# A change to a kernel

A Trainium2 kernel in Tile for eight cores. Each change is traced through the code before it is run; then its result is given, and at the end why.

## The inputs

From the reference program:

~~~python
kernel_name = 'mk_macaron_d1_jaxref_r8_72aaf0'
_drawn_inputs = setup_float32
def setup_float32(seed: int=0):
    np.random.seed(seed)
    _w = jnp.asarray
    def _L0_attn_setup():
        import jax, jax.numpy as jnp
        import numpy as np
        N_HEADS = 16
        ROPE_BASE = 10000.0
        def _rope(x):
            B, L, H, Dh = x.shape
            half = Dh // 2
            inv_freq = 1.0 / ROPE_BASE ** (jnp.arange(0, half, dtype=jnp.float32) / half)
            ang = jnp.arange(L, dtype=jnp.float32)[:, None] * inv_freq[None, :]
            cos = jnp.concatenate([jnp.cos(ang), jnp.cos(ang)], axis=-1).astype(x.dtype)
            sin = jnp.concatenate([jnp.sin(ang), jnp.sin(ang)], axis=-1).astype(x.dtype)
            cos = cos[None, :, None, :]
            sin = sin[None, :, None, :]
            x1, x2 = (x[..., :half], x[..., half:])
            rot = jnp.concatenate([-x2, x1], axis=-1)
            return x * cos + rot * sin
        key = jax.random.key(0)
        k1, k2, k3 = jax.random.split(key, 3)
        B, L, D = (2, 256, 128)
        x = jax.random.normal(k1, (B, L, D), dtype=jnp.float32)
        w_qkv = jax.random.normal(k2, (3 * D, D), dtype=jnp.float32) * D ** (-0.5)
        w_out = jax.random.normal(k3, (D, D), dtype=jnp.float32) * D ** (-0.5)
        return {'x': x, 'w_qkv': w_qkv, 'w_out': w_out}
    _L0_attn_in = _L0_attn_setup()
    def _L0_ffn_setup():
        import jax, jax.numpy as jnp
        import numpy as np
        B, S, D, E, F = (2, 256, 128, 14, 256)
        key = jax.random.key(0)
        k = jax.random.split(key, 4)
        h = jax.random.normal(k[0], (B, S, D), dtype=jnp.float32)
        router_w = jax.random.normal(k[1], (D, E), dtype=jnp.float32) * 0.02
        w1 = jax.random.uniform(k[2], (E, D, F), dtype=jnp.float32, minval=-1.0, maxval=1.0) * float(np.sqrt(6.0 / D))
        w2 = jax.random.uniform(k[3], (E, F, D), dtype=jnp.float32, minval=-1.0, maxval=1.0) * float(np.sqrt(6.0 / F))
        b1 = jnp.zeros((E, F), dtype=jnp.float32)
        b2 = jnp.zeros((E, D), dtype=jnp.float32)
        return {'h': h, 'router_w': router_w, 'w1': w1, 'b1': b1, 'w2': w2, 'b2': b2}
    _L0_ffn_in = _L0_ffn_setup()
    _d = {'L0_attn_x': _L0_attn_in['x'], 'L0_attn_w_qkv': _L0_attn_in['w_qkv'], 'L0_attn_w_out': _L0_attn_in['w_out'], 'L0_ffn_router_w': _L0_ffn_in['router_w'], 'L0_ffn_w1': _L0_ffn_in['w1'], 'L0_ffn_b1': _L0_ffn_in['b1'], 'L0_ffn_w2': _L0_ffn_in['w2'], 'L0_ffn_b2': _L0_ffn_in['b2']}
    _x0 = _d['L0_attn_x']
    _d['L0_attn_x'] = jax.random.normal(jax.random.fold_in(jax.random.key(0), 1), (4, 1024, 128), dtype=_x0.dtype)
    del _x0
    return _d
def setup_float32(seed=0):
    import zlib
    import numpy as np
    out = dict(_drawn_inputs(seed))
    spreads = {'L0_ffn_b1': (0.0, 0.711), 'L0_ffn_b2': (0.0, 0.684)}
    factors = {}
    for name, (base, spread) in spreads.items():
        noise = np.random.default_rng([zlib.crc32(name.encode()), seed]).standard_normal(out[name].shape)
        drawn = base * np.exp(spread * noise) if base else spread * noise
        out[name] = jnp.asarray(drawn.astype(out[name].dtype))
    for name, factor in factors.items():
        out[name] = (out[name] * factor).astype(out[name].dtype)
    return out
def setup_inputs():
    return {k: jnp.asarray(v).astype(jnp.bfloat16) for k, v in setup_float32(0).items()}
~~~

## The kernel

This version passes the check below.

~~~python
from functools import partial
import numpy as np
import ml_dtypes
import concourse.tile as tile
from concourse import mybir
import concourse.bass as bass
from concourse.libnrt import (
    PhysicalAddress,
    get_dma_mask_from_physical,
    logical_to_physical_core_id,
)
BF = mybir.dt.bfloat16
F32 = mybir.dt.float32
U32 = mybir.dt.uint32
AF = mybir.ActivationFunctionType
OP = mybir.AluOpType
ENG = mybir.EngineType
NE = 14
SCALE = 8.0 ** -0.5
def input_shard_spec():
    return {"L0_attn_x": (("core_a", "core_b"), "hbm", None)}
def _tables():
    p = np.arange(128)
    d = p % 8
    inv = 1.0 / 10000.0 ** (np.arange(4, dtype=np.float32) / 4.0)
    ang = np.arange(1024, dtype=np.float32)[:, None] * inv[None, :].astype(np.float32)
    perm = (4 * np.arange(128)[None, :] + np.arange(4)[:, None]).reshape(-1)
    perm = np.concatenate([perm, 512 + perm])
    c, s = np.cos(ang)[perm], np.sin(ang)[perm]
    cos = c[:, d % 4].T
    sin = s[:, d % 4].T
    tab = np.zeros((2, 128, 1024), np.float32)
    for h in range(2):
        tab[h, :, :512] = cos[:, h * 512 : h * 512 + 512]
        tab[h, :, 512:] = sin[:, h * 512 : h * 512 + 512]
    cf = np.zeros((128, 176), np.float32)
    cf[:, :14] = np.arange(14)[None, :]
    cf[:, 160:] = p[:, None] // 8 == np.arange(16)[None, :]
    cf[:, 18:22] = -0.5
    cf[:, 22] = np.e
    cf[:, 32:160] = np.eye(128)
    cb = np.eye(128).astype(np.float32)
    sel = np.zeros((NE, NE, 128), np.float32)
    for e in range(NE):
        sel[e, e, :] = 1.0
    bf = ml_dtypes.bfloat16
    blob = np.concatenate([cf.view(bf), cb.astype(bf)], axis=1)
    return tab.astype(bf), blob, sel.astype(bf)
def kernel(tc, ins, outs):
    nc = tc.nc
    x_in, out = ins["L0_attn_x"], outs[0]
    tab_np, cb_np, sel_np = _tables()
    tab_d = nc.inline_tensor(tab_np, name="rope_tab")
    cb_d = nc.inline_tensor(cb_np, name="const_bf16")
    sel_d = nc.inline_tensor(sel_np, name="const_sel")
    pid = nc.sync.partition_id()
    with (
        tc.sbuf_pool(name="const", bufs=1) as cp,
        tc.sbuf_pool(name="work", bufs=2) as wp,
        tc.sbuf_pool(name="probs", bufs=6) as prp,
        tc.psum_pool(name="ps", bufs=1) as pp,
    ):
        x0 = cp.tile([128, 4, 128], BF, name="x0")
        nc.sync.dma_start(out=x0[:], in_=x_in[0].rearrange("(p t) d -> p t d", t=4))
        cblob = cp.tile([128, 480], BF, name="cblob")
        nc.scalar.dma_start(out=cblob[:], in_=cb_d[:, :])
        w1 = cp.tile([128, NE, 256], BF, name="w1")
        nc.sync.dma_start(out=w1[:], in_=ins["L0_ffn_w1"][:, :, :].rearrange("e d f -> d e f"))
        rw = cp.tile([128, NE], BF, name="rw")
        nc.scalar.dma_start(out=rw[:], in_=ins["L0_ffn_router_w"][:, :])
        sel = cp.tile([NE, NE, 128], BF, name="sel")
        nc.scalar.dma_start(out=sel[:], in_=sel_d[:, :, :])
        bias = cp.tile([NE, 384], BF, name="bias")
        wq = cp.tile([128, 4, 128], BF, name="wq")
        nc.scalar.dma_start(
            out=wq[:, :3], in_=ins["L0_attn_w_qkv"][:, :].rearrange("(c p) d -> p c d", p=128)
        )
        nc.scalar.dma_start(out=wq[:, 3], in_=ins["L0_attn_w_out"][:, :])
        w2 = cp.tile([128, NE, 2, 128], BF, name="w2")
        nc.sync.dma_start(
            out=w2[:], in_=ins["L0_ffn_w2"][:, :, :].rearrange("e (p c) d -> p e c d", c=2)
        )
        tab = cp.tile([128, 1024], BF, name="tab")
        nc.sync.dma_start(
            out=tab[:], in_=tab_d[bass.ds(pid % 2, 1), :, :].rearrange("o p f -> p (o f)")
        )
        cf = cblob[:, :352].bitcast(F32)
        ident = cblob[:, 352:]
        identf = cf[:, 32:160]
        iota = cf[:, :NE]
        neghalf = cf[:, 18:22]
        w1v = w1[:].rearrange("d e (f c) -> d e c f", c=2)
        b1v = bias[:, :256].rearrange("e (f c) -> e c f", c=2)
        b2v = bias[:, 256:]
        warm = cp.tile([128, 512], BF, name="warm")
        nc.vector.memset(warm[:], 0.0)
        def keep_warm(k, tag="acc"):
            pz = pp.tile([128, 512], F32, tag=tag, name="pz")
            for _ in range(k):
                nc.tensor.matmul(pz[:], warm[:, :128], warm[:], start=True, stop=True)
        vaug = cp.tile([128, 8, 4, 4, 32], BF, name="vaug")
        vflat = vaug[:].rearrange("p k i (w jj) c -> p k (i w) jj c", jj=2)
        nc.gpsimd.memset(vaug[:, :4], 0.0)
        nc.vector.memset(vaug[:, 4:], 0.0)
        nc.gpsimd.dma_start(out=bias[:, :256], in_=ins["L0_ffn_b1"][:, :])
        nc.gpsimd.dma_start(out=bias[:, 256:], in_=ins["L0_ffn_b2"][:, :])
        wT = cp.tile([128, 6, 128], BF, name="wT")
        def prep_weights():
            pw = pp.tile([128, 4, 128], BF, tag="o", name="pw")
            for c in range(4):
                nc.tensor.transpose(pw[:, c], wq[:, c], ident)
            nc.scalar.copy(wT[:, :4], pw[:])
            for c in range(2):
                src = wT[:, c].rearrange("p (h t u) -> p h t u", t=2, u=4)
                dst = wT[:, 4 + c].rearrange("p (h t u) -> p h t u", t=2, u=4)
                nc.gpsimd.tensor_scalar(dst[:, :, 0], src[:, :, 1], -1.0, 1.0, op0=OP.mult, op1=OP.mult)
                nc.gpsimd.tensor_copy(dst[:, :, 1], src[:, :, 0])
        relaxed = [False]
        busy = set()
        def layernorm(xs, T):
            st = wp.tile([128, T, 6], F32, tag=f"st{T}", name="st")
            mv = wp.tile([128, T, 2], F32, tag=f"mv{T}", name="mv")
            for t in range(T):
                nc.vector.bn_stats(st[:, t], xs[:, t])
            for t in range(T):
                nc.vector.bn_aggr(mv[:, t], st[:, t])
            ve = wp.tile([128, T], F32, tag=f"ve{T}", name="ve")
            nc.vector.tensor_scalar(ve[:], mv[:, :, 1], 1e-5, None, op0=OP.add)
            rs = wp.tile([128, T], F32, tag=f"rs{T}", name="rs")
            nc.gpsimd.tensor_tensor(rs[:], ve[:], neghalf[:, :T], op=OP.pow)
            yield
            if relaxed[0]:
                yield
            h = wp.tile([128, T, 128], BF, tag=f"h{T}", name="h")
            for t in range(T):
                nc.vector.tensor_scalar(
                    h[:, t], xs[:, t], mv[:, t, 0:1], rs[:, t : t + 1], op0=OP.subtract, op1=OP.mult
                )
            return h
        def transposed(h, T, key):
            ps = pp.tile([128, T, 128], BF, tag="m", name="psT")
            for t in range(T):
                nc.tensor.transpose(ps[:, t], h[:, t], ident)
            hT = wp.tile([128, T * 128], BF, tag=f"hT{key}", name="hT", bufs=4)
            nc.vector.tensor_copy(hT[:], ps[:].rearrange("p t n -> p (t n)"))
            return hT
        def front(xs, T, use_act):
            n = T * 128
            h = yield from layernorm(xs, T)
            yield
            hT = transposed(h, T, f"f{T}")
            yield
            lg = pp.tile([128, T, 16], F32, tag="m", name="lg")
            for t in range(T):
                nc.tensor.matmul(lg[:, t, :NE], hT[:, t * 128 : t * 128 + 128], rw[:], start=True, stop=True)
            ls = wp.tile([128, T, NE], F32, tag=f"ls{T}", name="ls")
            nc.vector.tensor_copy(ls[:], lg[:, :, :NE])
            mx = wp.tile([128, T, 8], F32, tag=f"mx{T}", name="mx")
            ix = wp.tile([128, T, 8], U32, tag=f"ix{T}", name="ix")
            oh = wp.tile([128, T, NE], BF, tag=f"oh{T}", name="oh")
            for t in range(T):
                nc.vector.max(mx[:, t], ls[:, t])
            for t in range(T):
                nc.vector.max_index(ix[:, t], mx[:, t], ls[:, t])
            ixf = wp.tile([128, T], F32, tag=f"ixf{T}", name="ixf")
            nc.vector.tensor_copy(ixf[:], ix[:, :, 0])
            for t in range(T):
                nc.vector.tensor_scalar(oh[:, t], iota, ixf[:, t : t + 1], None, op0=OP.is_equal)
            yield
            if relaxed[0]:
                yield
            po = pp.tile([NE, n], BF, tag="m", name="po")
            for t in range(T):
                nc.tensor.transpose(po[:, t * 128 : t * 128 + 128], oh[:, t], ident)
            ohT = wp.tile([NE, n], BF, tag=f"ohT{T}", name="ohT", bufs=4)
            nc.vector.tensor_copy(ohT[:], po[:])
            yield
            sh = wp.tile([128, T, NE], F32, tag=f"sh{T}", name="sh")
            nc.gpsimd.tensor_tensor(
                sh[:], ls[:], mx[:, :, 0:1].to_broadcast([128, T, NE]), op=OP.subtract
            )
            ex = wp.tile([128, T, NE], F32, tag=f"ex{T}", name="ex", bufs=4)
            if use_act:
                nc.scalar.activation(ex[:], sh[:], AF.Exp)
            else:
                nc.gpsimd.tensor_tensor(
                    ex[:], cf[:, 22:23].unsqueeze(1).to_broadcast([128, T, NE]), sh[:], op=OP.pow
                )
            return hT[:], ohT[:], ex
        def gate(ex, T):
            sm = wp.tile([128, T], F32, tag=f"sm{T}", name="sm")
            nc.vector.reduce_sum(sm[:], ex[:], axis=mybir.AxisListType.X)
            gw = wp.tile([128, T], F32, tag=f"gw{T}", name="gw")
            nc.vector.reciprocal(gw[:], sm[:])
            nc.vector.tensor_scalar(gw[:], gw[:], 0.5, None, op0=OP.mult)
            return gw
        def masks_by_dma(M, ohT, T):
            n = T * 128
            dr = tc.dram_tile([NE, n], BF)
            nc.sync.dma_start(out=dr[:, :], in_=ohT)
            nc.sync.dma_start(out=M, in_=dr.unsqueeze(0).to_broadcast([128, NE, n]))
        def hidden(T, tag):
            busy.add(tag)
            return pp.tile([128, 2, T * 128], F32, tag=tag, name="hid")
        def masks(T):
            return wp.tile([128, NE, T * 128], BF, tag=f"M{T}", name="M")
        def moe_up(T, hT, ohT, M, hid, per, lead=2, by_pe=False):
            n = T * 128
            xm = wp.tile([128, NE, n], BF, tag=f"xm{T}", name="xm")
            chunks = [range(e0, min(e0 + per, NE)) for e0 in range(0, NE, per)]
            def prepare(es):
                ee = slice(es[0], es[-1] + 1)
                if by_pe:
                    pm = pp.tile([128, per, n], F32, tag="S", name="pm", bufs=2)
                    for e in es:
                        nc.tensor.matmul(pm[:, e - es[0]], sel[:, e], ohT, start=True, stop=True)
                    nc.scalar.copy(M[:, ee], pm[:, : len(es)])
                nc.vector.tensor_tensor(
                    xm[:, ee], M[:, ee], hT.unsqueeze(1).to_broadcast([128, len(es), n]), op=OP.mult
                )
            def up(es):
                for e in es:
                    for c in range(2):
                        nc.tensor.matmul(
                            hid[:, c], w1v[:, e, c], xm[:, e], start=(e == 0 and c == 0), stop=False,
                            skip_group_check=True,
                        )
            fill = by_pe and T == 2
            for k in range(min(lead, len(chunks))):
                prepare(chunks[k])
                if fill:
                    keep_warm(2 + 2 * k)
                    yield
            for k in range(len(chunks)):
                yield 1
                if k + lead < len(chunks):
                    prepare(chunks[k + lead])
                up(chunks[k])
            yield
            for c in range(2):
                nc.tensor.matmul(hid[:, c], b1v[:, c], ohT, start=False, stop=(c == 1), skip_group_check=True)
        def moe_gelu(hid, T):
            g = wp.tile([128, 2, T * 128], BF, tag=f"g{T}", name="g")
            nc.scalar.activation(g[:], hid[:], AF.Gelu)
            busy.discard("hid")
            return g
        def moe_down(xs, T, res, ohTs, exs, M, g, on_act):
            n = T * 128
            per = T // len(ohTs)
            def bias2():
                for u, ohT in enumerate(ohTs):
                    s = slice(u * per * 128, (u + 1) * per * 128)
                    a = (ohT, b2v) if T == 1 else (b2v, ohT)
                    nc.tensor.matmul(po2[:, s], *a, start=False, stop=True, skip_group_check=True)
            def gates():
                gs = [gate(ex, per) for ex in exs]
                return [gs[t // per][:, t % per : t % per + 1] for t in range(T)]
            gm = wp.tile([128, NE, 2, n], BF, tag=f"gm{T}", name="gm")
            po2 = pp.tile([128, n], F32, tag="o", name="po2")
            busy.add("o")
            step = 2 if T == 2 else 4
            chunks = [range(e0, min(e0 + step, NE)) for e0 in range(0, NE, step)]
            def masked(es):
                ee, ne = slice(es[0], es[-1] + 1), len(es)
                nc.vector.tensor_tensor(
                    gm[:, ee],
                    M[:, ee].unsqueeze(2).to_broadcast([128, ne, 2, n]),
                    g[:].unsqueeze(1).to_broadcast([128, ne, 2, n]),
                    op=OP.mult,
                )
            masked(chunks[0])
            for k, es in enumerate(chunks):
                yield 1
                if k + 1 < len(chunks):
                    masked(chunks[k + 1])
                for e in es:
                    for c in range(2):
                        first = e == 0 and c == 0
                        if T == 1:
                            nc.tensor.matmul(po2[:], gm[:, e, c], w2[:, e, c], start=first, stop=False, skip_group_check=True)
                        else:
                            nc.tensor.matmul(po2[:], w2[:, e, c], gm[:, e, c], start=first, stop=False, skip_group_check=True)
            gw = gates()
            bias2()
            if T == 1:
                nc.vector.scalar_tensor_tensor(
                    res[:, 0], po2[:], gw[0], xs[:, 0], op0=OP.mult, op1=OP.add
                )
                busy.discard("o")
                return
            yield
            oT = wp.tile([128, n], BF, tag=f"oT{T}", name="oT")
            if on_act:
                nc.scalar.copy(oT[:], po2[:])
            else:
                nc.vector.tensor_copy(oT[:], po2[:])
            busy.discard("o")
            yield
            pb = pp.tile([128, T, 128], BF, tag="m", name="pb")
            for t in range(T):
                nc.tensor.transpose(pb[:, t], oT[:, t * 128 : t * 128 + 128], ident)
            for t in range(T):
                nc.vector.scalar_tensor_tensor(
                    res[:, t], pb[:, t], gw[t], xs[:, t], op0=OP.mult, op1=OP.add
                )
        def run(g):
            while True:
                try:
                    next(g)
                except StopIteration as s:
                    return s.value
        x1 = cp.tile([128, 4, 128], F32, name="x1")
        qm = cp.tile([128, 16, 512], BF, name="qm")
        kvo = [cp.tile([128, 512], BF, name=f"kvo{g}") for g in range(2)]
        kvr = [cp.tile([128, 512], BF, name=f"kvr{g}") for g in range(2)]
        def qkv(g):
            ts = slice(2 * g, 2 * g + 2)
            h2 = yield from layernorm(x1[:, ts], 2)
            yield
            hT = transposed(h2, 2, "a")
            yield
            pq = pp.tile([128, 2, 256], F32, tag="S", name="pq", bufs=2)
            pr = pp.tile([128, 2, 256], F32, tag="S", name="pr", bufs=2)
            for rot, t in ((4, pr), (0, pq)):
                for c in range(2):
                    nc.tensor.matmul(t[:, c], wT[:, (1 - c) + rot], hT[:], start=True, stop=True)
            pv = pp.tile([128, 2, 128], F32, tag="m", name="pv")
            for t in range(2):
                nc.tensor.matmul(pv[:, t], hT[:, t * 128 : t * 128 + 128], wT[:, 2], start=True, stop=True)
            rot = pr
            if g == 0:
                rot = wp.tile([128, 2, 256], BF, tag="rot", name="rot", bufs=1)
                nc.scalar.copy(rot[:], pr[:])
            nc.scalar.copy(kvo[g][:, 256:], pv[:].rearrange("p t d -> p (t d)"))
            yield
            s = slice(g * 256, g * 256 + 256)
            cos, sin = tab[:, s], tab[:, 512 + g * 256 : 768 + g * 256]
            a = wp.tile([128, 2, 256], BF, tag="ra", name="ra")
            b = wp.tile([128, 2, 256], BF, tag="rb", name="rb")
            nc.vector.tensor_tensor(a[:], pq[:], cos.unsqueeze(1).to_broadcast([128, 2, 256]), op=OP.mult)
            nc.vector.tensor_tensor(b[:], rot[:], sin.unsqueeze(1).to_broadcast([128, 2, 256]), op=OP.mult)
            nc.vector.tensor_tensor(kvo[g][:, :256], a[:, 0], b[:, 0], op=OP.add)
            q = wp.tile([128, 256], BF, tag="q", name="q")
            nc.vector.tensor_tensor(q[:], a[:, 1], b[:, 1], op=OP.add)
            def separate(j):
                for h in range(j, 16, 4):
                    nc.vector.tensor_scalar(qm[:, h, s], q[:], cf[:, 160 + h : 161 + h], None, op0=OP.mult)
            separate(0)
            expand_v(kvo[g], 2 * g)
            exchange(g)
            expand_v(kvr[g], 2 * g + 1)
            for j in range(1, 4):
                yield
                separate(j)
        def expand_v(src, slot):
            v = src[:, 256:].rearrange("p (t iw jj d) -> p t iw jj d", t=2, iw=8, jj=2)
            for jj in range(2):
                nc.gpsimd.tensor_copy(
                    vflat[:, 2 * slot : 2 * slot + 2, :, jj, 16 * jj : 16 * jj + 8], v[:, :, :, jj]
                )
        def phys(logical):
            return PhysicalAddress.from_phys(logical_to_physical_core_id(logical))
        def hop(arm, rank):
            base = arm.logical - arm.logical % 8
            dst = phys(base + rank)
            return dst, get_dma_mask_from_physical(arm.pa.phys, dst.phys)
        def exchange(g):
            with tc.collective(
                replica_groups=[list(range(8))], shared_outs=[kvr[g][:]], sems=1, stream=f"x{g}"
            ) as cc:
                (rs,) = cc.sems
                for arm in tc.SwitchCoreId([ENG.Pool], n=128):
                    dst, mask = hop(arm, arm.logical % 8 ^ 1)
                    cc.remote_dma(
                        kvr[g][:], kvo[g][:], remote_sem=rs, pid=dst.pnc, routing_id=dst.rid,
                        dma_engine_mask=mask,
                    )
                    cc.wait_inc(rs, mask.bit_count(), acquire=[kvr[g][:]])
        def both(main, side):
            side = list(side)
            for _ in main:
                for g in list(side):
                    try:
                        next(g)
                    except StopIteration:
                        side.remove(g)
            return side
        def alternate(*gens):
            both(gens[0], gens[1:])
            for g in gens[1:]:
                run(g)
        class Result:
            def __init__(self, g):
                self.g, self.v = g, None
            def __iter__(self):
                self.v = yield from self.g
        def dummy(func):
            d = wp.tile([128, 1], F32, tag="dummy", name="dummy")
            nc.scalar.activation(d[:], cf[:, 22:23], func)
        order = tc.manual_schedule(engines={ENG.PE, ENG.Activation, ENG.DVE})
        order.__enter__()
        ts = [slice(0, 2), slice(2, 4)]
        dummy(AF.Gelu)
        keep_warm(9)
        fr = [Result(front(x0[:, ts[g]], 2, False)) for g in range(2)]
        f0, f1 = (iter(f) for f in fr)
        next(f0)
        next(f1)
        for jj in range(2):
            nc.vector.memset(vflat[:, :, :, jj, 16 * jj + 8 : 16 * jj + 9], 1.0)
        next(f0)
        next(f0)
        keep_warm(3)
        next(f1)
        next(f0)
        keep_warm(1)
        next(f1)
        keep_warm(2)
        next(f0)
        run(f0)
        hT0, ohT0, ex0 = fr[0].v
        M0, M1 = masks(2), masks(2)
        hid0 = hidden(2, "hid")
        i0 = moe_up(2, hT0, ohT0, M0[:], hid0, 4, by_pe=True)
        next(i0)
        next(f1)
        next(i0)
        next(i0)
        next(i0)
        next(f1)
        run(f1)
        hT1, ohT1, ex1 = fr[1].v
        masks_by_dma(M1[:], ohT1, 2)
        run(i0)
        g0 = moe_gelu(hid0, 2)
        prep_weights()
        d0 = moe_down(x0[:, ts[0]], 2, x1[:, ts[0]], [ohT0], [ex0], M0, g0, True)
        for _ in range(9):
            next(d0)
        hid1 = hidden(2, "acc")
        i1 = moe_up(2, hT1, ohT1, M1[:], hid1, 2)
        def second():
            g1 = moe_gelu(hid1, 2)
            dummy(AF.Exp)
            yield
            yield from moe_down(x0[:, ts[1]], 2, x1[:, ts[1]], [ohT1], [ex1], M1, g1, False)
            yield from qkv(1)
        sec = second()
        first = qkv(0)
        next(i1)
        next(i1)
        run(d0)
        next(first)
        next(i1)
        next(i1)
        next(first)
        next(first)
        next(i1)
        next(first)
        run(i1)
        next(sec)
        keep_warm(6, "o")
        next(first)
        x2 = cp.tile([128, 4, 128], F32, name="x2")
        xo = cp.tile([128, 4, 128], BF, name="xo")
        kts = []
        for g in range(2):
            for src in (kvo[g], kvr[g]):
                kts += [src[:, :128], src[:, 128:256]]
        side = []
        crowded = [False]
        def attention():
            pend = None
            accs = {}
            for t0, T, keys, key_acc, off, done in phases:
                QB = T * 128
                nk = 512 // QB
                qs = slice(t0 * 128, t0 * 128 + QB)
                for k0 in range(keys[0], keys[1], nk):
                    for j in range(4):
                        pts = []
                        for ih in range(2):
                            sp = pp.tile([128, 2, nk, QB], F32, tag="S", name="sp", bufs=2)
                            for kk in range(nk):
                                for i2 in range(2):
                                    i = ih * 2 + i2
                                    r = slice(32 * i, 32 * i + 32) if crowded[0] else slice(0, 128)
                                    nc.tensor.matmul(
                                        sp[:, i2, kk], kts[k0 + kk][r], qm[r, 4 * i + j, qs],
                                        start=True, stop=True,
                                    )
                            pt = prp.tile([128, 2, nk, QB], BF, tag="pt", name="pt")
                            nc.scalar.activation(pt[:], sp[:], AF.Exp, scale=SCALE)
                            pts.append(pt)
                            if ih == 0:
                                yield
                        if pend:
                            pend()
                        fresh = key_acc not in accs
                        if fresh:
                            accs[key_acc] = pp.tile([128, 2, QB], F32, tag="acc", name="acc")
                        a = accs[key_acc][:, :, off : off + QB]
                        end = done if k0 + nk == keys[1] and j == 3 else None
                        pend = partial(weigh, a, pts, k0, j, nk, fresh, t0, T, end)
                        yield
            pend()
        def weigh(acc, pts, k0, j, nk, fresh, t0, T, done):
            for kk in range(nk):
                for i in range(4):
                    r = slice(32 * i, 32 * i + 32)
                    nc.tensor.matmul(
                        acc[r, j // 2], vaug[:, k0 + kk, i, j], pts[i // 2][:, i % 2, kk],
                        start=fresh and kk == 0, stop=done is not None and kk == nk - 1,
                        skip_group_check=True,
                    )
            if done is not None:
                of = wp.tile([128, 2, T * 128], F32, tag=f"of{T}", name="of")
                nc.vector.tensor_copy(of[:], acc)
                side.append(chain(normalise(of, t0, T), done))
        def normalise(of, t0, T):
            yield
            pt_ = pp.tile([128, T, 2, 128], F32, tag="m", name="ptT")
            for t in range(T):
                for w in range(2):
                    nc.tensor.transpose(pt_[:, t, w], of[:, w, t * 128 : t * 128 + 128], identf)
            rc = wp.tile([128, T, 2, 8], F32, tag=f"rc{T}", name="rc")
            nc.vector.reciprocal(rc[:], pt_[:].rearrange("p t w (h c) -> p t w h c", c=16)[:, :, :, :, 8])
            ot = wp.tile([128, T, 128], BF, tag=f"ot{T}", name="ot")
            for t in range(T):
                pt5 = pt_[:, t].rearrange("p w (i jj c) -> p w i jj c", i=4, jj=2)
                o5 = ot[:, t].rearrange("p (i w jj d) -> p i w jj d", i=4, w=2, jj=2)
                rc5 = rc[:, t].rearrange("p w (i jj) -> p w i jj", jj=2)
                for w in range(2):
                    nc.vector.tensor_tensor(
                        o5[:, :, w], pt5[:, w, :, :, :8],
                        rc5[:, w].unsqueeze(3).to_broadcast([128, 4, 2, 8]), op=OP.mult,
                    )
            yield
            pa = pp.tile([128, T, 128], BF, tag="m", name="pa")
            for t in range(T):
                nc.tensor.transpose(pa[:, t], ot[:, t], ident)
            at = wp.tile([128, T, 128], BF, tag=f"at{T}", name="at")
            nc.vector.tensor_copy(at[:], pa[:])
            yield
            pj = pp.tile([128, T, 128], F32, tag="m", name="pj")
            for t in range(T):
                nc.tensor.matmul(pj[:, t], at[:, t], wT[:, 3], start=True, stop=True)
            nc.vector.tensor_tensor(x2[:, t0 : t0 + T], pj[:], x1[:, t0 : t0 + T], op=OP.add)
        class Early:
            M = hid = None
            left = 2
            ohTs, exs = [None, None], [None, None]
            def tile(self, t):
                hT, ohT, ex = yield from front(x2[:, t : t + 1], 1, True)
                self.ohTs[t], self.exs[t] = ohT, ex
                if self.M is None:
                    self.M, self.hid = masks(2), hidden(2, "hid")
                s = slice(t * 128, t * 128 + 128)
                masks_by_dma(self.M[:, :, s], ohT, 1)
                for _ in range(5):
                    yield
                yield from moe_up(1, hT, ohT, self.M[:, :, s], self.hid[:, :, s], 4)
                self.left -= 1
                if t == 0:
                    return
                yield
                while self.left:
                    yield
                g = moe_gelu(self.hid, 2)
                keep_warm(8, "o")
                yield
                yield from moe_down(x2[:, 0:2], 2, xo[:, 0:2], self.ohTs, self.exs, self.M, g, False)
                yield
                gather(0)
        early = Early()
        third = {}
        def third_up():
            hT, ohT, ex = yield from front(x2[:, 2:3], 1, True)
            M = masks(1)
            masks_by_dma(M[:], ohT, 1)
            for _ in range(5):
                yield
            hid = hidden(1, "hid")
            yield from moe_up(1, hT, ohT, M[:], hid, 4)
            third.update(hid=hid, M=M, ohT=ohT, ex=ex)
        def third_down():
            g = moe_gelu(third["hid"], 1)
            yield
            yield from moe_down(
                x2[:, 2:3], 1, xo[:, 2:3], [third["ohT"]], [third["ex"]], third["M"], g, False
            )
        def last():
            hT, ohT, ex = yield from front(x2[:, 3:4], 1, False)
            M, hid = masks(1), hidden(1, "acc")
            yield from moe_up(1, hT, ohT, M[:], hid, 8, by_pe=True)
            g = moe_gelu(hid, 1)
            yield
            yield from moe_down(x2[:, 3:4], 1, xo[:, 3:4], [ohT], [ex], M, g, False)
        def chain(*gens):
            for g in gens:
                yield from g
        allx = [cp.tile([128, 7, 256], BF, name=f"allx{p}") for p in range(2)]
        outv = out[:, :, :].rearrange("b (h p t) d -> p (b h) (t d)", h=2, t=4)
        def gather(p):
            xof = xo[:, 2 * p : 2 * p + 2].rearrange("p t d -> p (t d)")
            cols = slice(256 * p, 256 * p + 256)
            with tc.collective(
                replica_groups=[list(range(8))], shared_outs=[allx[p][:]], sems=1, stream=f"gather{p}"
            ) as cc:
                (rs,) = cc.sems
                for arm in tc.SwitchCoreId([ENG.Pool], n=128):
                    rank = arm.logical % 8
                    if rank != 0:
                        dst, mask = hop(arm, 0)
                        cc.remote_dma(
                            allx[p][:, rank - 1], xof, remote_sem=rs, pid=dst.pnc, routing_id=dst.rid,
                            dma_engine_mask=mask,
                        )
                    else:
                        cc.wait_entry_barrier(synchronizes=[])
                        base = arm.logical
                        tot = 0
                        for r in range(1, 8):
                            tot += get_dma_mask_from_physical(phys(base + r).phys, arm.pa.phys).bit_count()
                        cc.wait_inc(rs, tot, acquire=[allx[p][:]])
            if p == 0:
                nc.gpsimd.dma_start(out=outv[:, 0, cols], in_=xof)
                nc.gpsimd.dma_start(out=outv[:, 1:8, cols], in_=allx[p][:])
            else:
                nc.sync.dma_start(out=outv[:, 0, cols], in_=xof)
                nc.sync.dma_start(out=outv[:, 1:5, cols], in_=allx[p][:, :4])
                nc.scalar.dma_start(out=outv[:, 5:8, cols], in_=allx[p][:, 4:])
        relaxed[0] = True
        def blank():
            for p in range(2):
                nc.vector.memset(allx[p][:], 0.0)
                yield
        phases = [
            (0, 2, (0, 4), "a", 0, None),
            (0, 1, (4, 8), "a", 0, early.tile(0)),
            (1, 1, (4, 8), "a", 128, early.tile(1)),
            (2, 1, (0, 8), "b", 0, third_up()),
            (3, 1, (0, 8), "c", 0, last()),
        ]
        side += [first, chain(sec, blank())]
        weight = {}
        for _ in attention():
            total = 0
            for g in list(side):
                w = weight.get(id(g), 0)
                if total + w <= 1:
                    total += w
                    try:
                        weight[id(g)] = next(g) or 0
                    except StopIteration:
                        side.remove(g)
            crowded[0] = total >= 1
        relaxed[0] = False
        end = side.pop()
        alternate(end, chain(*side, third_down()))
        order.__exit__(None, None, None)
        gather(1)
~~~

## The check

Each version is built for the chip and then run in the instruction-level simulator with its race detector on. The run must end, and the outputs must be finite and agree with the reference within bounds. A version can fail by a data race, a semaphore race, a deadlock, NaN or inf, wrong values, a read of memory that it has not written, or a refusal by the build. The simulator fills memory that was never written with NaN and refuses most reads of bytes that still belong to an earlier tile. Tile gives a tile its slot at its first write; tiles of one tag take their slots in the order in which the code first writes them, while other ready work may be reordered; a deadlock over slots is found when the kernel is built. The race detector takes semaphore waits and drains, with what follows from them, as order. Queue order serves between TensorE's matmuls and transposes, except in the row-tile case below; on another engine it does not order a compute instruction's write after an earlier compute instruction's read, whatever the distance. It also counts as data races, when nothing orders them, two engines on one PSUM bank and 32-partition quadrant, reads included; two matmuls from different row tiles of one tiling mode into one bank and quadrant; and two Pool instructions in which different Q7 cores both read or both write the same 16 partitions, the cores being counted from each operand's start partition. A wait on an engine's compute instruction covers its earlier compute instructions. Most reads of SBUF or PSUM bytes last written under another tensor's name are refused, padding included.

## Change 1, to the kernel above

~~~diff
--- before.py
+++ after.py
@@ -17,6 +17,7 @@
 ENG = mybir.EngineType
 NE = 14
 SCALE = 8.0 ** -0.5
+SAFE = 64.0
 def input_shard_spec():
     return {"L0_attn_x": (("core_a", "core_b"), "hbm", None)}
 def _tables():
@@ -44,7 +45,8 @@
     for e in range(NE):
         sel[e, e, :] = 1.0
     bf = ml_dtypes.bfloat16
-    blob = np.concatenate([cf.view(bf), cb.astype(bf)], axis=1)
+    blk = p[:, None] // 8 == p[None, :] // 8
+    blob = np.concatenate([cf.view(bf), cb.astype(bf), blk.astype(bf)], axis=1)
     return tab.astype(bf), blob, sel.astype(bf)
 def kernel(tc, ins, outs):
     nc = tc.nc
@@ -62,7 +64,7 @@
     ):
         x0 = cp.tile([128, 4, 128], BF, name="x0")
         nc.sync.dma_start(out=x0[:], in_=x_in[0].rearrange("(p t) d -> p t d", t=4))
-        cblob = cp.tile([128, 480], BF, name="cblob")
+        cblob = cp.tile([128, 608], BF, name="cblob")
         nc.scalar.dma_start(out=cblob[:], in_=cb_d[:, :])
         w1 = cp.tile([128, NE, 256], BF, name="w1")
         nc.sync.dma_start(out=w1[:], in_=ins["L0_ffn_w1"][:, :, :].rearrange("e d f -> d e f"))
@@ -85,7 +87,8 @@
             out=tab[:], in_=tab_d[bass.ds(pid % 2, 1), :, :].rearrange("o p f -> p (o f)")
         )
         cf = cblob[:, :352].bitcast(F32)
-        ident = cblob[:, 352:]
+        ident = cblob[:, 352:480]
+        blk = cblob[:, 480:]
         identf = cf[:, 32:160]
         iota = cf[:, :NE]
         neghalf = cf[:, 18:22]
@@ -313,6 +316,7 @@
         qm = cp.tile([128, 16, 512], BF, name="qm")
         kvo = [cp.tile([128, 512], BF, name=f"kvo{g}") for g in range(2)]
         kvr = [cp.tile([128, 512], BF, name=f"kvr{g}") for g in range(2)]
+        qs = {}
         def qkv(g):
             ts = slice(2 * g, 2 * g + 2)
             h2 = yield from layernorm(x1[:, ts], 2)
@@ -342,6 +346,7 @@
             nc.vector.tensor_tensor(kvo[g][:, :256], a[:, 0], b[:, 0], op=OP.add)
             q = wp.tile([128, 256], BF, tag="q", name="q")
             nc.vector.tensor_tensor(q[:], a[:, 1], b[:, 1], op=OP.add)
+            qs[g] = q
             def separate(j):
                 for h in range(j, 16, 4):
                     nc.vector.tensor_scalar(qm[:, h, s], q[:], cf[:, 160 + h : 161 + h], None, op0=OP.mult)
@@ -519,6 +524,8 @@
                 side.append(chain(normalise(of, t0, T), done))
         def normalise(of, t0, T):
             yield
+            while not settled:
+                yield
             pt_ = pp.tile([128, T, 2, 128], F32, tag="m", name="ptT")
             for t in range(T):
                 for w in range(2):
@@ -546,6 +553,9 @@
             for t in range(T):
                 nc.tensor.matmul(pj[:, t], at[:, t], wT[:, 3], start=True, stop=True)
             nc.vector.tensor_tensor(x2[:, t0 : t0 + T], pj[:], x1[:, t0 : t0 + T], op=OP.add)
+            nc.vector.copy_predicated(
+                x2[:, t0], unsafe[:].to_broadcast([128, 128]), x2s[:, t0]
+            )
         class Early:
             M = hid = None
             left = 2
@@ -572,6 +582,97 @@
                 yield from moe_down(x2[:, 0:2], 2, xo[:, 0:2], self.ohTs, self.exs, self.M, g, False)
                 yield
                 gather(0)
+        bound = cp.tile([128, 6], F32, name="bound")
+        unsafe = cp.tile([128, 1], U32, name="unsafe")
+        x2s = cp.tile([128, 4, 128], F32, name="x2s")
+        ones = cp.tile([128, 128], BF, name="ones")
+        nc.gpsimd.memset(x2s[:], 0.0)
+        nc.gpsimd.memset(ones[:], 1.0)
+        def norms(a, b, cols):
+            sq = wp.tile([128, 2, 256], BF, tag="sq", name="sq")
+            for n, src in enumerate((a, b)):
+                nc.gpsimd.tensor_tensor(sq[:, n], src, src, op=OP.mult)
+            yield
+            yield
+            yield
+            ps = pp.tile([128, 2, 256], F32, tag="m", name="psn")
+            nc.tensor.matmul(ps[:].rearrange("p n c -> p (n c)"), blk, sq[:].rearrange("p n c -> p (n c)"), start=True, stop=True)
+            nc.vector.reduce_max(cols, ps[:], axis=mybir.AxisListType.X)
+            yield
+        def guard():
+            b2 = bound[:].rearrange("p (a b) -> p a b", b=2)
+            while 0 not in qs:
+                yield
+            yield from norms(qs[0][:], kvo[0][:, :256], b2[:, 0])
+            while 1 not in qs:
+                yield
+            for _ in range(2):
+                yield
+            yield from norms(qs[1][:], kvo[1][:, :256], b2[:, 1])
+            yield from norms(kvr[0][:, :256], kvr[1][:, :256], b2[:, 2])
+            m2 = wp.tile([128, 2], F32, tag="m2", name="m2")
+            nc.vector.tensor_tensor(m2[:], bound[:, 0:2], bound[:, 2:4], op=OP.max)
+            m1 = wp.tile([128, 1], F32, tag="m1", name="m1")
+            nc.vector.reduce_max(m1[:], bound[:, 4:6], axis=mybir.AxisListType.X)
+            nc.vector.tensor_tensor(m1[:], m1[:], m2[:, 1:2], op=OP.max)
+            nc.vector.tensor_tensor(m1[:], m1[:], m2[:, 0:1], op=OP.mult)
+            ok = wp.tile([128, 1], BF, tag="ok", name="ok")
+            nc.vector.tensor_scalar(ok[:], m1[:], (SAFE / SCALE) ** 2, None, op0=OP.is_le)
+            yield
+            yield
+            pc = pp.tile([128, 1], F32, tag="m", name="pc")
+            nc.tensor.matmul(pc[:], ones[:], ok[:], start=True, stop=True)
+            nc.vector.tensor_scalar(unsafe[:], pc[:], 127.5, None, op0=OP.is_lt)
+            for _ in range(3):
+                yield
+            flag = nc.values_load(
+                unsafe[0:1, 0:1], engines=[ENG.PE, ENG.Activation, ENG.DVE], min_val=0, max_val=1
+            )
+            yield
+            with tc.If(flag):
+                for t in range(4):
+                    exact(t)
+            settled.append(True)
+        settled = []
+        def exact(t):
+            q = slice(t * 128, t * 128 + 128)
+            sums = wp.tile([128, 16], F32, tag="sums", name="sums")
+            av = wp.tile([128, 16, 8], F32, tag="av", name="av")
+            for h in range(16):
+                i, j = h // 4, h % 4
+                sp = pp.tile([128, 4, 256], F32, tag="S", name="spx", bufs=2)
+                for n, src in enumerate((kvo[0], kvr[0], kvo[1], kvr[1])):
+                    nc.tensor.matmul(sp[:, n], qm[:, h, q], src[:, :256], start=True, stop=True)
+                mx = wp.tile([128, 1], F32, tag="mxx", name="mxx")
+                nc.vector.reduce_max(mx[:], sp[:].rearrange("p n c -> p (n c)"), axis=mybir.AxisListType.X)
+                nc.vector.tensor_scalar(mx[:], mx[:], -SCALE, None, op0=OP.mult)
+                pr = wp.tile([128, 8, 128], BF, tag="prx", name="prx")
+                nc.scalar.activation(
+                    pr[:].rearrange("p k c -> p (k c)"), sp[:].rearrange("p n c -> p (n c)"), AF.Exp,
+                    bias=mx[:], scale=SCALE, accum_out=sums[:, h : h + 1],
+                )
+                pT = pp.tile([128, 8, 128], BF, tag="S", name="pTx", bufs=2)
+                for k in range(8):
+                    nc.tensor.transpose(pT[:, k], pr[:, k], ident)
+                pc = wp.tile([128, 8, 128], BF, tag="pcx", name="pcx")
+                nc.vector.tensor_copy(pc[:], pT[:])
+                po = pp.tile([128, 8], F32, tag="m", name="pox")
+                for k in range(8):
+                    c = 16 * (j % 2)
+                    nc.tensor.matmul(po[:], pc[:, k], vaug[:, k, i, j, c : c + 8], start=k == 0, stop=k == 7)
+                nc.vector.tensor_copy(av[:, h], po[:])
+            nc.vector.reciprocal(sums[:], sums[:])
+            o = wp.tile([128, 16, 8], BF, tag="ox", name="ox")
+            nc.vector.tensor_tensor(
+                o[:], av[:], sums[:].unsqueeze(2).to_broadcast([128, 16, 8]), op=OP.mult
+            )
+            pa = pp.tile([128, 128], BF, tag="m", name="pax")
+            nc.tensor.transpose(pa[:], o[:].rearrange("p h d -> p (h d)"), ident)
+            at = wp.tile([128, 128], BF, tag="atx", name="atx")
+            nc.vector.tensor_copy(at[:], pa[:])
+            pj = pp.tile([128, 128], F32, tag="m", name="pjx")
+            nc.tensor.matmul(pj[:], at[:], wT[:, 3], start=True, stop=True)
+            nc.vector.tensor_tensor(x2s[:, t], pj[:], x1[:, t], op=OP.add)
         early = Early()
         third = {}
         def third_up():
@@ -642,7 +743,7 @@
             (2, 1, (0, 8), "b", 0, third_up()),
             (3, 1, (0, 8), "c", 0, last()),
         ]
-        side += [first, chain(sec, blank())]
+        side += [first, chain(sec, blank()), guard()]
         weight = {}
         for _ in attention():
             total = 0
~~~

### Trace

1. The hunks, in the diff's order:
- `SAFE = 64.0`; `blk` (128×128 block mask) joins the blob; `cblob` grows from 480 to 608 columns, `ident` becomes 352:480, and `blk` is 480:608.
- `qs = {}` and `qs[g] = q` keep the "q" tiles for later.
- `normalise` waits on `settled` and ends with a `copy_predicated` into `x2`.
- New const tiles: `bound`, `unsafe`, `x2s`, `ones`; two Pool memsets.
- `norms` and `guard`: Pool squares, PSUM tag "m", DVE reductions, `values_load`, `tc.If`.
- `exact(t)`: PSUM tags "S" and "m", new work tags.
- `side` gains `guard()` in third place.

2. Blob widths. `cf` is 176 fp32 = 352 bf16, plus 128 plus 128 = 608, equal to the tile. `ident` keeps its bytes. Names: `attention` assigns its own local `qs`, so it hides nothing from `guard`. `unsafe`, `x2s` and `settled` are bound before any generator that uses them is advanced. This closes.

3. SBUF space, in bytes per partition with 32-byte padding.
- Const before: 67,296. Added: 256 + 32 + 32 + 2,048 + 256 = 2,624, giving 69,920.
- Probs: 6 × 2,048 = 12,288.
- Work before: masks, xm and gm 86,016; layernorm 2,112; hT 5,120; front 5,312; gate 256; g and oT 4,096; qkv 6,144; dummy 64; normalise 3,200. Sum 112,320.
- Work added: sq 2,048; m2, m1, ok, mxx 256; sums 128; av 1,024; prx 4,096; pcx 4,096; ox and atx 1,024. Sum 12,672.
- Total 207,200. The Trainium skill's SBUF page leaves about 208 KiB (212,992) after the descriptor scratch. It fits, with about 5,600 to spare.

4. PSUM. "S" takes 2 slots of 2 banks; "acc", "o", "m" and "hid" take one bank each: 8 in all. `spx` is 4×256×4 = 4 KiB, as large as `sp`. Each `spx[:, n]` is 1 KiB inside one bank. `pTx` is 2 KiB, `psn` is 2 KiB, and `pc`, `pox`, `pax`, `pjx` are smaller. No tag grows.

5. Does the guard's schedule delay something that a group or slot depends on? Call the attention yields a1 to a64. Phases end at a16, a24, a32, a48 and a64. `sec` has already yielded once: seven `yield 1` at a1 to a7, bias at a8, `oT` at a9, layernorm at a10 and a11 (relaxed), `h` at a12, transpose at a13, `pq` at a14, and `qs[1]` at a15. `separate(3)` is at a18. `guard` follows `sec` in `side`, so it sees `qs[1]` at a15.

6. `guard`: first squares at a1, `psn` at a4, waiting until a15, two yields, squares at a17, `psn` at a20, kvr squares at a21, `psn` at a24, `ok` at a25, `pc` and `unsafe` at a27, `values_load` at a30, and `tc.If` plus `settled` at a31. Tile 0's `normalise` enters `side` at a26 and yields, then spins from a27 to a30. It goes on at a31 in the same pass, since `guard` stands earlier in the list. Without the wait it would go on at a27, so tile 0 is four yields late.

7. That matters in bank "hid". Both Early tiles share one `hid`, and `start=(e == 0 and c == 0)` of tile 1 clears the bits of the whole bank; the Trainium skill's PSUM page says that an open group's next matmul would then overwrite. From `pt_` at step p: `pj` and layernorm p+2, `h` p+4, `lg` p+6, `po` p+8, five yields from p+9, `prepare` p+14, `up` of the four chunks p+15 to p+18, `b1v` p+19.

8. Tile 0 has p = 31, so its `up` runs at a46 to a49 and its `b1v` comes at a50. Tile 1 enters at a34, so p = 35 and its first `up` is at a50. Both fall on the same pass. Weights at a50: tile 0 last yielded 0, so it is stepped and ends; tile 1 has weight 1, total 1, and is stepped. Tile 0 stands first in `side`, so PE order is tile 0's `b1v`, then tile 1's `start`. No throttling happens before: at a49 tile 0 has weight 1 and tile 1 weight 0. The group is closed by one position. It does not break.

9. Slot order of "hid". Tile 1's `b1v` is at a54 and the gelu at a55. `third_up` enters at a50, p = 51, so its first write to its own `hid` would be p+15 = 66, after the gelu. Two-slot work tags of T=1 now see tile 0 and tile 1 four steps apart; `ls1`, `mx1` and `mv1` live at most three steps, `xm1` has two slots, and hT, ohT and ex have four. No cycle arises. `crowded` changes only which masked rows are contracted: `sp`'s two i2 halves sit 2 KiB apart, so different row tiles use different banks.

10. "m" and "S" across yields. Every "m" user, old and new, writes and reads within one step. At a31 `pq` and `pr` were consumed at a15, and each `sp` has its Exp emitted before the yield. The open `acc` is in another bank. Inside `exact`, per head: `spx`, Exp, `pTx`, copy, `pox`, copy; each slot's release precedes the next claim in every engine's order.

11. Operands. Pool squares read `q`, `kvo` and `kvr`, all SBUF, all from partition 0, so each core stays on its own 16 partitions. `psn` is one 512-column matmul. `reduce_max` gives [128,2] into `b2[:, a]`, and three calls fill all six columns before `m2` reads them. Both "q" tiles stay in the two slots. `kvr` is read after the collective's `acquire`.

12. `unsafe` as U32 receives a comparison, 0 or 1. `pc` sums 128 ones exactly. `copy_predicated` has [128,128] output, a broadcast [128,1] mask and fp32 data, all at partition 0; `x2s` is fully written by the memset even when the branch is skipped. Every phase with `done` has T = 1, so `t0` alone covers its tile.

13. Does the branch run on these inputs? Layernormed rows times weights of spread 128^-0.5 give q and k of about unit variance over 8 dims, with squared norms of some tens. The product is a few thousand at most, against (64 × 2.83)² ≈ 32,768. `unsafe` is 0 and results equal the old path. If taken, `exact` reads `qm` (complete at a18) and `vaug` in the order kvo0, kvr0, kvo1, kvr1, matching slots 0 to 3.

14. Control flow. `exact` uses only PE, Activation and DVE, the three engines of `values_load`. How the builder balances semaphores round a skipped `tc.If` under `manual_schedule` is not printed. No printed line conflicts with it.

15. End of loop: `side.pop()` still yields the last `normalise` chain, appended after a64; `guard` has left at a31. `settled` is true, so nothing spins.

16. Weighing: the riskiest change is tile 0's lateness in bank "hid", closed by list order at a50. Space is tight but sufficient. The unseen part is the `tc.If` lowering. The forecast is that the version passes.

Verdict before the run: it passes the check (chance of passing: 73 in 100).

### Result

The version passed the check.

## Why change 1 passed

A near version deadlocked:

~~~text
concourse.bass_interp.DeadlockException: Deadlock detected!
Tile prx_1622 (needed by I-1611, BassTileConditionalBlock from kernel.py::632) is waiting for a slot of tag 'pt' of pool 'probs' (bufs=6); only 3 of that tag's slots are held (by pt_1559, pt_1570, pt_1609), but this control-flow block can't start until as many are free as its body uses.
If the tiles on a line above must be live at the same time, raise bufs= for their tag or give some of them another tag.
Core 0, ins I-3645, InstMatmult from kernel.py::532 deadlocked waiting for instruction I-1611, BassTileConditionalBlock from kernel.py::632 to start in instruction I-3645
[cut]
~~~

From that version to this one:

~~~diff
--- before.py
+++ after.py
@@ -647,5 +647,5 @@
                 nc.vector.reduce_max(mx[:], sp[:].rearrange("p n c -> p (n c)"), axis=mybir.AxisListType.X)
                 nc.vector.tensor_scalar(mx[:], mx[:], -SCALE, None, op0=OP.mult)
-                pr = prp.tile([128, 8, 128], BF, tag="pt", name="prx")
+                pr = wp.tile([128, 8, 128], BF, tag="prx", name="prx")
                 nc.scalar.activation(
                     pr[:].rearrange("p k c -> p (k c)"), sp[:].rearrange("p n c -> p (n c)"), AF.Exp,
@@ -655,5 +655,5 @@
                 for k in range(8):
                     nc.tensor.transpose(pT[:, k], pr[:, k], ident)
-                pc = prp.tile([128, 8, 128], BF, tag="pt", name="pcx")
+                pc = wp.tile([128, 8, 128], BF, tag="pcx", name="pcx")
                 nc.vector.tensor_copy(pc[:], pT[:])
                 po = pp.tile([128, 8], F32, tag="m", name="pox")
~~~

The easiest place to break is the start of the block `with tc.If(flag):`. The near message states the rule: a control-flow block "can't start until as many are free as its body uses". The trace's count puts the block at a31, just after an `ih == 0` yield of `attention`. Three `pt` tiles are then live: two in `pend`, whose `weigh` matmuls are not yet issued, and the one whose Exp has just been issued. That matches "only 3 of that tag's slots are held".

In the near version `exact` took `prx` and `pcx` from `prp` under "pt". Its body makes 2 × 16 × 4 = 128 such tiles, and by the message the three free slots are fewer than the body uses; it does not print how many that is. Those three are released by `weigh` matmuls that PE issues after the block, and the message shows a later PE instruction, the transpose into `pt_` in `normalise` (line 532 by the diff's line numbers), waiting for the block: PE's later work stands behind it, which closes a cycle. It would arise even if the branch were never taken.

Here `pr = wp.tile([128, 8, 128], BF, tag="prx", name="prx")` and the `pcx` line use tags that nothing outside the body holds. The body still shares "S" and "m" with outside code, but at a31 the current `sp` has its Exp issued earlier, and every "m" user ends within its own step. All those slots can come free without the block.

On a chip. No chip run of this version is shown, and a pass in the simulator leaves that open.

The trace in hindsight. The forecast was right, but the trace did not state the rule that decides. Step 10 came nearest: "every "m" user, old and new, writes and reads within one step" and "each `sp` has its Exp emitted before the yield" do show that the shared PSUM slots are free at the block. It looked at slots per claim, not at the body's whole demand on entry, and it never asked whether `prx` or `pcx` shares a tag held across a yield. Step 3 lists both as own tags without using that. Step 6's a31 is what lets the three held slots be counted.



Step 14 rested on unseen `tc.If` lowering; the run settles it for the simulator and this input. The taken branch is not run if step 13's estimate holds.

To carry over. When a `tc.If` body is placed between the yields of interleaved generators, list each tag its body uses and check that, at the block's place in the order, no slot the body needs is held by a tile whose last reader comes after the block.
